# A change to a kernel

A Trainium2 kernel in raw Bass. Each change is traced through the code before it is run; then its result is given, and at the end why.

## The inputs

The reference program's inputs, by name, type and shape:

~~~text
x: float32 [2, 256, 128]
ctx_1024: float32 [2, 512, 128]
mask_1x1xSxS2_ik0: int32 [1, 1, 256, 512]
L0_attn_in_proj_weight: float32 [384, 128]
L0_attn_in_proj_bias: float32 [384]
L0_attn_rel_pos_keys: float32 [33, 128]
L0_attn_out_w: float32 [128, 128]
L0_attn_out_b: float32 [128]
L0_xattn_wq: float32 [128, 128]
L0_xattn_bq: float32 [128]
L0_xattn_wk: float32 [128, 128]
L0_xattn_bk: float32 [128]
L0_xattn_wv: float32 [128, 128]
L0_xattn_bv: float32 [128]
L0_xattn_wo: float32 [128, 128]
L0_xattn_bo: float32 [128]
L0_ffn_gate_w: float32 [128, 8]
L0_ffn_gate_b: float32 [8]
L0_ffn_w1: float32 [8, 128, 512]
L0_ffn_b1: float32 [8, 512]
L0_ffn_w2: float32 [8, 512, 128]
L0_ffn_b2: float32 [8, 128]
L0_ffn_ws1: float32 [128, 512]
L0_ffn_bs1: float32 [512]
L0_ffn_ws2: float32 [512, 128]
L0_ffn_bs2: float32 [128]
~~~

## The kernel

This version passes the check below. Parts that the changes do not touch are left out, as marked.

~~~python
from contextlib import ExitStack
import concourse.bass as bass
from concourse import mybir
F32 = mybir.dt.float32
F32R = mybir.dt.float32r
BF16 = mybir.dt.bfloat16
I32 = mybir.dt.int32
U32 = mybir.dt.uint32
ALU = mybir.AluOpType
ACT = mybir.ActivationFunctionType
AX = mybir.AxisListType
P = 128
B = 2
S = 256
SK = 512
H = 16
D = P // H
NT = B * S // P
QT = S // P
KT = SK // P
E = 8
EX = E + 1
HID = 512
HC = HID // P
GH = 4
NG = H // GH
QROWS = 32
KROWS = 2 + 3 * D
VROWS = 16
STEPS = B * NG
LN_EPS = 1e-5
HEAD_SCALE = float(D) ** -0.5
NEG = -1e9
LOWEST = -3.0e38
WARM = 32
KEEP = (8, 2, 3, 4, 2, 6, 3, 2, 6)
SPLIT_FROM = 4
IN_STEPS = 15
REL = 16
PROJ_W = 4 * P
ROW = {}
_at = 0
for _name, _n in (("in_b", 3 * P), ("rel", 3 * D), ("out_b", P), ("bq", P), ("bv", P), ("bo", P),
                  ("gate_b", E), ("iota", E), ("e", 4), ("minus_half", 4)):
    ROW[_name] = (_at, _at + _n)
    _at += _n
ROW_N = _at
COL = {}
_at = 0
for _name, _n in (("ident", P), ("out_w", P), ("wq", P), ("wo", P), ("gate_w", E), ("b1", EX * HC), ("bk", 1)):
    COL[_name] = (_at, _at + _n)
    _at += _n
COL_N = _at
def decoder_layer(nc, x_t_w, x_tok, ctx_w, cols, rows, b2_rows, mask, w1, w2, heads, weights, out):
    with ExitStack() as ctx:
        def sb(name, shape, dt=F32):
            return ctx.enter_context(nc.sbuf_tensor(name, shape, dt))
        def sem(name):
            return ctx.enter_context(nc.semaphore(name))
        def views(region, *shapes):
            out, at = [], 0
            for shape in shapes:
                n = 1
                for k in shape:
                    n *= k
                v = region[:, at:at + n]
                names = "abcd"[:len(shape)]
                if len(shape) > 1:
                    v = v.rearrange(f"p ({' '.join(names)}) -> p {' '.join(names)}", **dict(zip(names, shape)))
                out.append(v)
                at += n
            assert at <= region.shape[1]
            return out
        region_p = sb("region_p", [P, 2 * GH * KT * S])
        region_m = sb("region_m", [P, QT * SK + B * PROJ_W])
        region_n = sb("region_n", [P, QT * SK])
        region_x = sb("region_x", [P, B * S + PROJ_W])
        region_j = sb("region_j", [P, 4 * SK // 2])
        region_b = sb("region_b", [P, NT * P])
        region_t = sb("region_t", [P, NT * P])
        [xw] = views(region_x, (B * S + PROJ_W,))
        kf, kh_, kl_, cw, qkkv, prod, xtok = views(
            region_p, (B * SK,), (B * SK,), (B * SK,), (B * SK + 2 * P,),
            (NT, PROJ_W), (B, B, QT * P),
            (NT, P))
        kh, kl = kh_.bitcast(F32R), kl_.bitcast(F32R)
        col = sb("col", [P, COL_N])
        row = sb("row", [P, ROW_N])
        b2r = sb("b2r", [EX, P])
        msk, bias_qkkv = views(region_m, (QT, SK), (B, PROJ_W))
        msk = msk.bitcast(I32)
        w1s = sb("w1s", [P, EX, HID])
        w2s = sb("w2s", [P, EX, HC, P])
        def rw(name):
            return row[:, ROW[name][0]:ROW[name][1]]
        def cl(name):
            return col[:, COL[name][0]:COL[name][1]]
# ... lines 98 to 135 left out
        att2, ot = views(region_x, (NT, P), (2, S))
        [att2_t, comb_t] = views(region_t, (S,), (S,))
        x2, x2_t = views(region_n, (NT, P), (B, S))
        logit = sb("logit", [P, NT, E])
# ... lines 140 to 146 left out
        hot = sb("hot", [P, NT, E])
        comb = sb("comb", [P, NT, EX])
        hs, acc, fin = views(region_m, (4, S), (B, S), (NT, P))
        spare = sb("spare", [P, HID], F32R)
# ... lines 151 to 158 left out
        chunk += [kx[:, NG - 1, g, SK:SK + HID] for g in range(GH)]
        chunk += [qm_t[:, :, :].rearrange("p k n -> p (k n)"), spare[:, :]]
        order = [E] + list(range(E))
        w_high, w_low = chunk[0::2], chunk[1::2]
        cb = pt[:, 0:4, :].rearrange("p s n -> p (s n)").rearrange("p (b e n) -> p b e n", b=B, e=E)
        bank = [ctx.enter_context(nc.psum_tensor(f"bank{i}", [P, 512], F32)) for i in range(8)]
        turn = bank[7]
        in_row, in_xw, in_cw, in_col = sem("in_row"), sem("in_xw"), sem("in_cw"), sem("in_col")
        in_x, in_mask, in_w1, in_w2, in_b2 = sem("in_x"), sem("in_mask"), sem("in_w1"), sem("in_w2"), sem("in_b2")
        ones_ready, in_ones, heads_done, kx_rows, out_done = sem("ones_ready"), sem("in_ones"), sem("heads_done"), sem("kx_rows"), sem("out_done")
        qkv_ready, qkv_taken = sem("qkv_ready"), sem("qkv_taken")
        sd_ready, se_ready = sem("sd_ready"), sem("se_ready")
        gone_ready, qx_pad = sem("gone_ready"), sem("qx_pad")
        wh_ready, wl_ready, x2t_ready, x2l_ready = (
            sem("wh_ready"), sem("wl_ready"), sem("x2t_ready"), sem("x2l_ready"))
        comb_stored = sem("comb_stored")
        cb_ready = [sem(f"cb_ready{j}") for j in range(E // 2)]
        high_by_v, high_by_a, low_by_v, low_by_g = sem("high_by_v"), sem("high_by_a"), sem("low_by_v"), sem("low_by_g")
        mul_done = sem("mul_done")
        att_ready = sem("att_ready")
        var_ready, rstd_ready = sem("var_ready"), sem("rstd_ready")
        x1_ready, xb_ready, x1b_ready = sem("x1_ready"), sem("xb_ready"), sem("x1b_ready")
        kt_ready, kt_taken = sem("kt_ready"), sem("kt_taken")
        v_ready, v_taken = sem("v_ready"), sem("v_taken")
        kx_zero_v, kx_zero_g, kx_zero_a, vx_pad = sem("kx_zero_v"), sem("kx_zero_g"), sem("kx_zero_a"), sem("vx_pad")
        kl_ready, identb_ready = sem("kl_ready"), sem("identb_ready")
        mbias_ready, mt_ready, mt_taken = sem("mbias_ready"), sem("mt_ready"), sem("mt_taken")
        qx_ready, qxt_ready, qxt_taken = sem("qx_ready"), sem("qxt_ready"), sem("qxt_taken")
        turn_full, turn_free = sem("turn_full"), sem("turn_free")
        s_ready, max_done, negmax_ready = sem("s_ready"), sem("max_done"), sem("negmax_ready")
        st_ready, exp_done = sem("st_ready"), sem("exp_done")
        pv_ready, pv_taken, pv_zero = sem("pv_ready"), sem("pv_taken"), sem("pv_zero")
        x2_ready, comb_ready = sem("x2_ready"), sem("comb_ready")
        gap_ready, e2_ready = sem("gap_ready"), sem("e2_ready")
        up_ready, gelu_done, down_done, acc_done = sem("up_ready"), sem("gelu_done"), sem("down_done"), sem("acc_done")
        fin_ready = sem("fin_ready")
        warm_ready = sem("warm_ready")
        v_chain, g_chain = sem("v_chain"), sem("g_chain")
        inside = {(0, 2): "att_t1", (1, 0): "out_w1", (1, 3): "x1_t1", (2, 0): "q1", (2, 2): "qt2", (2, 3): "qt3",
                  (3, 0): "o0", (6, 0): "att2_t0", (6, 1): "wo0", (7, 0): "x2_t0", (7, 1): "gate0", (7, 3): "o6"}
        for i in range(3, STEPS):
            inside[i, 2] = f"o{i - 2}"
        turns = ["att_t0", "out_w0", "x1_t0", "q0", "qm0"]
        for i in range(STEPS):
            turns += [inside[i, g] for g in range(GH) if (i, g) in inside]
            if i + 1 < STEPS:
                turns.append(f"qm{i + 1}")
        later = {1: "o7", 3: "att2_t1", 6: "wo1", 8: "b20", 10: "x2_t1", 13: "gate1", 18: "comb_t1",
                 38: "fin0", 44: "b21"}
        turns += ["comb_t0"] + [later[u] for u in sorted(later)] + ["fin1"]
        taken = {u + 4: what for u, what in later.items()}
        turn_no = {what: k for k, what in enumerate(turns)}
        def full(what):
            return turn_no[what] + 1
        UNITS = B * EX * HC
        AHEAD = 4
        block = ctx.enter_context(nc.Block())
        def score_bank(n):
            return bank[(0, 1, 4, 5)[n % 4]] if n < 2 * GH else bank[n % 2]
        @block.sync
        def _(sp):
            sp.dma_start(xw[:, :], x_t_w).then_inc(in_xw, 16)
            sp.dma_start(cw[:, :], ctx_w).then_inc(in_cw, 16)
            sp.dma_start(col[:, :], cols).then_inc(in_col, 16)
            sp.dma_start(xtok[:, :, :], x_tok).then_inc(in_x, 16)
            sp.dma_start(msk[:, :, :], mask).then_inc(in_mask, 16)
            sp.wait_ge(ones_ready, 1)
            sp.wait_ge(kx_zero_v, 1)
            sp.wait_ge(kx_zero_a, 1)
            sp.wait_ge(kx_zero_g, 1)
            for g in range(GH):
                sp.dma_start(kx[32 * g:32 * g + 2, :, g, :].bitcast(F32),
                             ones[0:2, :].unsqueeze(1).broadcast_to([2, NG, B * SK])).then_inc(in_ones, 16)
            parts = heads.rearrange("h d j n -> (h d) j n")
            sp.wait_ge(kt_taken, 4)
            for j in (0, 2):
                sp.dma_start(parts[:, j, :], kh_[:, :]).then_inc(heads_done, 16)
            sp.wait_ge(kl_ready, 1)
            sp.dma_start(parts[:, 1, :], kl_[:, :]).then_inc(heads_done, 16)
            sp.wait_ge(heads_done, 16 * 3)
            for g in range(GH):
                sp.dma_start(kx[32 * g + 2:32 * g + KROWS, :, g, :].bitcast(F32),
                             heads.rearrange("(a g) d j n -> g (d j) a n", g=GH)[g]).then_inc(kx_rows, 16)
            sp.dma_start(w1s[:, :, :], w1).then_inc(in_w1, 16)
            sp.dma_start(b2r[:, :], b2_rows).then_inc(in_b2, 16)
            sp.dma_start(w2s[:, :, :, :], w2).then_inc(in_w2, 16)
            for b in range(B):
                sp.wait_ge(turn_free, full(f"comb_t{b}"))
                sp.dma_start(weights[b], comb_t[0:E, 0:S]).then_inc(comb_stored, 16)
                sp.wait_ge(comb_stored, 16 * (b + 1))
                sp.wait_ge(pv_ready, STEPS - 1)
                for e in range(0, E, 2):
                    if b:
                        sp.wait_ge(mul_done, e + 2)
                    sp.dma_start(cb[:, b, e:e + 2, :].rearrange("p e n -> p (e n)"),
                                 weights[b, e:e + 2, :].rearrange("e n -> (e n)").unsqueeze(0)
                                 .broadcast_to([P, 2 * S])).then_inc(cb_ready[e // 2], 16)
            for b in range(B):
                sp.wait_ge(fin_ready, b + 1)
                sp.dma_start(out[b].rearrange("(t p) d -> p t d", p=P), fin[:, 2 * b:2 * b + 2, :])\
                    .then_inc(out_done, 16)
            sp.wait_ge(out_done, 16 * B)
        @block.gpsimd
        def _(pool):
            pool.memset(ones[0:2, :], 1.0).then_inc(ones_ready, 1)
            pool.memset(kx[:, 2:4, :, :].bitcast(F32), 0.0).then_inc(kx_zero_g, 1)
            pool.wait_ge(in_row, 16)
            pool.wait_ge(in_x, 16)
            pool.tensor_tensor(xb[:, :, :], xtok[:, :, :], rw("out_b").unsqueeze(1).broadcast_to([P, NT, P]),
                               ALU.add).then_inc(xb_ready, 1)
            pool.wait_ge(in_mask, 16)
            pool.tensor_scalar(gone[:, :, :], msk[:, :, :], 0.0, None, ALU.is_equal).then_inc(gone_ready, 1)
            pool.wait_ge(kt_taken, 4)
            pool.tensor_tensor(kl[:, :], kf[:, :], kh[:, :].bitcast(F32), ALU.subtract).then_inc(kl_ready, 1)
            pool.memset(qx[:, :, :, 0:2], 0.0).then_inc(qx_pad, 1)
            pool.memset(qx[:, :, :, 2 + 3 * D:QROWS], 0.0).then_inc(qx_pad, 1)
            pool.memset(vx[:, :, :, D:D + 1], 1.0).then_inc(vx_pad, 1)
            pool.memset(vx[:, :, :, D + 1:VROWS], 0.0).then_inc(vx_pad, 1)
            pool.memset(comb[:, :, E:EX], 1.0).then_inc(vx_pad, 1)
            def inv_sqrt(k, t0):
                pool.wait_ge(var_ready, k)
                pool.tensor_tensor(rstd[:, t0:t0 + 2], vare[:, t0:t0 + 2], rw("minus_half")[:, 0:2], ALU.pow)\
                    .then_inc(rstd_ready, 1)
            def router_exp(b):
                pool.wait_ge(gap_ready, b + 1)
                pool.tensor_tensor(e2[:, 2 * b:2 * b + 2], rw("e")[:, 0:2], gap[:, 2 * b:2 * b + 2], ALU.pow)\
                    .then_inc(e2_ready, 1)
            def weights_low(m):
                pool.wait_ge(wh_ready, m + 1)
                src = w1s[:, order[m // 2], :] if m % 2 == 0 else \
                    w2s[:, order[m // 2], :, :].rearrange("p c n -> p (c n)")
                pool.tensor_tensor(w_low[m], src, w_high[m].bitcast(F32), ALU.subtract).then_inc(wl_ready, 1)
            inv_sqrt(1, 0)
            inv_sqrt(2, 2)
            pool.wait_ge(x1_ready, 2)
            pool.tensor_tensor(x1b[:, :, :], x1[:, :, :], rw("bo").unsqueeze(1).broadcast_to([P, NT, P]),
                               ALU.add).then_inc(x1b_ready, 1)
            for m in range(IN_STEPS):
                weights_low(m)
                if m == 10:
                    inv_sqrt(3, 0)
                if m == 13:
                    router_exp(0)
            for u in range(UNITS):
                if u % 2 == 0:
                    pool.wait_ge(high_by_v, u // 2 + 1)
                    if u >= 4:
                        pool.wait_ge(down_done, u - 3)
                    pool.tensor_tensor(h_low[:, u % 4, :], hs[:, u % 4, :], h_high[:, u % 4, :].bitcast(F32),
                                       ALU.subtract).then_inc(low_by_g, 1)
                if u == 11:
                    inv_sqrt(4, 2)
                if u in (13, 14, 15):
                    weights_low(2 + u)
                if u == 17:
                    router_exp(1)
                if u == 43:
                    inv_sqrt(5, 0)
            inv_sqrt(6, 2)
        @block.scalar
        def _(act):
            act.dma_start(row[:, :], rows).then_inc(in_row, 16)
            act.wait_ge(kx_zero_v, 1)
            act.activation(kx[:, 1, :, :], kx[:, 0, :, :].bitcast(F32), ACT.Copy).then_inc(kx_zero_a, 1)
            act.wait_ge(in_col, 16)
            for b in range(B):
                act.wait_ge(kt_ready, b + 1)
                act.activation(kf[:, b * SK:(b + 1) * SK], bank[4 + b][:, :], ACT.Identity, bias=cl("bk"))\
                    .then_inc(kt_taken, 1)
                act.activation(kh[:, b * SK:(b + 1) * SK], bank[4 + b][:, :], ACT.Identity, bias=cl("bk"))\
                    .then_inc(kt_taken, 1)
            def self_exp(t):
                act.wait_ge(sd_ready, t + 1)
                act.activation(se[:, t, :, :], sd[:, t, :, :], ACT.Exp, scale=HEAD_SCALE).then_inc(se_ready, 1)
            def take(what, dst, src):
                act.wait_ge(turn_full, full(what))
                act.activation(dst, src, ACT.Copy).then_inc(turn_free, 1)
            def weights_high(m):
                src = w1s[:, order[m // 2], :] if m % 2 == 0 else \
                    w2s[:, order[m // 2], :, :].rearrange("p c n -> p (c n)")
                act.activation(w_high[m], src, ACT.Copy).then_inc(wh_ready, 1)
            def take_x2(b):
                act.wait_ge(turn_full, full(f"x2_t{b}"))
                act.activation(x2_t[:, b, :], turn[:, 0:S], ACT.Copy).then_inc(x2t_ready, 1)
                act.activation(x2h[:, b, :], turn[:, 0:S], ACT.Copy).then_inc(turn_free, 1)
            def unit_high(u):
                act.wait_ge(gelu_done, u + 1)
                if u >= 4:
                    act.wait_ge(down_done, u - 3)
                act.activation(h_high[:, u % 4, :], hs[:, u % 4, :], ACT.Copy).then_inc(high_by_a, 1)
            def take_values(i):
                if i >= 2:
                    act.wait_ge(turn_full, full(f"o{i - 2}"))
                act.wait_ge(pv_ready, i + 1)
                act.activation(ot[:, i % 2, :], bank[6][:, 0:S], ACT.Copy).then_inc(pv_taken, 1)
            self_exp(0)
            take("att_t0", att_t[:, 0:S], turn[:, 0:S])
            for half in range(2):
                act.wait_ge(mt_ready, half + 1)
                act.activation(mbias_t[:, 2 * half:2 * half + 2, :].rearrange("p k q -> p (k q)"),
                               bank[1 + 2 * half][:, :], ACT.Copy).then_inc(mt_taken, 1)
            take("x1_t0", x1_t[:, 0:S], turn[:, 0:S])
            self_exp(1)
            for pair in range(2):
                act.wait_ge(qxt_ready, pair + 1)
                act.activation(qx_t[:, 2 * pair:2 * pair + 2, 0:S],
                               bank[2 + pair][:, :].rearrange("p (a q) -> p a q", a=2), ACT.Copy)\
                    .then_inc(qxt_taken, 1)
            for i in range(STEPS):
                for g in range(GH):
                    n = GH * i + g
                    act.wait_ge(st_ready, n + 1)
                    if i >= 2:
                        act.wait_ge(pv_ready, i - 1)
                    pair = 2 + 2 * (n % 2)
                    for j in range(2):
                        act.activation(pt[:, n % (2 * GH), 512 * j:512 * j + 512], bank[pair + j][:, :], ACT.Exp)\
                            .then_inc(exp_done, 1)
                    if g == 0 and i >= 2:
                        take_values(i - 2)
                    what = inside.get((i, g))
                    if what == "att_t1":
                        take(what, att_t[:, S:2 * S], turn[:, 0:S])
                    if what == "x1_t1":
                        take(what, x1_t[:, S:2 * S], turn[:, 0:S])
                    if what in ("qt2", "qt3"):
                        pair = int(what[2]) - 2
                        take(what, qx_t[:, 2 * pair:2 * pair + 2, S:2 * S],
                             turn[:, :].rearrange("p (a q) -> p a q", a=2))
                    if what == "att2_t0":
                        take(what, att2_t[:, :], turn[:, 0:S])
                    if what == "x2_t0":
                        take_x2(0)
                    m = GH * (i - SPLIT_FROM) + g
                    if m == 0:
                        act.wait_ge(in_w1, 16)
                        act.wait_ge(in_w2, 16)
                    if 0 <= m < IN_STEPS:
                        weights_high(m)
                    if (i, g) == (STEPS - 1, 2):
                        take_values(STEPS - 2)
            for u in range(UNITS):
                e, hc = order[u // HC % EX], u % HC
                act.wait_ge(up_ready, u + 1)
                if u >= 4:
                    act.wait_ge(low_by_v if u % 2 else low_by_g, (u - 4) // 2 + 1)
                act.activation(hs[:, u % 4, :], bank[u % 4][:, 0:S], ACT.Gelu,
                               bias=col[:, COL["b1"][0] + e * HC + hc:COL["b1"][0] + e * HC + hc + 1])\
                    .then_inc(gelu_done, 1)
                if u % 2 == 0 and u:
                    unit_high(u - 1)
                if u == 0:
                    take("comb_t0", comb_t[0:EX, :], turn[0:EX, 0:S])
                if u == 1:
                    take_values(STEPS - 1)
                what = taken.get(u)
                if what == "att2_t1":
                    take(what, att2_t[:, :], turn[:, 0:S])
                if what == "x2_t1":
                    take_x2(1)
                if what == "comb_t1":
                    act.wait_ge(comb_stored, 16)
                    take(what, comb_t[0:EX, :], turn[0:EX, 0:S])
                if u in (11, 12, 13):
                    weights_high(4 + u)
            unit_high(UNITS - 1)
        @block.tensor
        def _(pe):
            def turn_begin(what):
                if turn_no[what]:
                    pe.wait_ge(turn_free, turn_no[what])
            pe.wait_ge(warm_ready, 1)
            for k in range(WARM):
                pe.matmul(turn[:, 0:P], ident_b[:, :], ident_b[:, :], start=True, stop=True)
            def keep_clock(n, into):
                for k in range(n):
                    pe.matmul(into[:, 0:P], ident, ident, start=True, stop=True)
            pe.wait_ge(in_xw, 16)
            for t in range(NT):
                pe.matmul(bank[t][:, :], xw[:, t * P:(t + 1) * P], xw[:, B * S:B * S + PROJ_W],
                          start=True, stop=True).then_inc(qkv_ready, 1)
            pe.wait_ge(in_cw, 16)
            for b in range(B):
                pe.matmul(bank[4 + b][:, :], cw[:, B * SK:B * SK + P], cw[:, b * SK:(b + 1) * SK],
                          start=True, stop=True).then_inc(kt_ready, 1)
            for b in range(B):
                if b == 1:
                    pe.wait_ge(qkv_taken, 1)
                for k in range(KT):
                    mm = pe.matmul(bank[6 * (1 - b)][:, k * P:(k + 1) * P],
                                   cw[:, (b * KT + k) * P:(b * KT + k + 1) * P],
                                   cw[:, B * SK + P:B * SK + 2 * P], start=True, stop=True)
                mm.then_inc(v_ready, 1)
            def masks_t():
                pe.wait_ge(mbias_ready, QT)
                pe.wait_ge(qkv_taken, NT)
                for half in range(2):
                    for k in range(2):
                        for q in range(QT):
                            kt = 2 * half + k
                            mm = pe.transpose(bank[1 + 2 * half][:, (k * QT + q) * P:(k * QT + q + 1) * P],
                                              mbias[:, q, kt * P:(kt + 1) * P], ident)
                    mm.then_inc(mt_ready, 1)
            def turn_tiles(what, src, b):
                turn_begin(what)
                for q in range(QT):
                    mm = pe.transpose(turn[:, q * P:(q + 1) * P], src[:, 2 * b + q, :], ident)
                mm.then_inc(turn_full, 1)
            def turn_product(what, lhs, rhs, n):
                turn_begin(what)
                for q in range(QT):
                    mm = pe.matmul(turn[:, q * P:q * P + n], lhs[:, q * P:(q + 1) * P], rhs, start=True, stop=True)
                mm.then_inc(turn_full, 1)
            def parts_t(dst, b, pair, done):
                for a2 in range(2):
                    for q in range(QT):
                        a = 2 * pair + a2
                        mm = pe.transpose(dst[:, (a2 * QT + q) * P:(a2 * QT + q + 1) * P],
                                          qx[:, 2 * b + q, GH * a:GH * a + GH, :], ident)
                mm.then_inc(done, 1)
            def issue(what):
                b = int(what[-1])
# ... lines 481 to 528 left out
            def scores(i, g):
                b, a = i // NG, i % NG
                for q in range(QT):
                    n = 2 * (GH * i + g) + q
                    behind = 4 if n < 2 * GH else 2
                    if n >= behind:
                        pe.wait_ge(max_done, n - behind + 1)
                    pe.matmul(score_bank(n)[:, :], qx_t[:, a, (2 * b + q) * P:(2 * b + q + 1) * P],
                              kx[:, a, g, b * SK:(b + 1) * SK], start=True, stop=True).then_inc(s_ready, 1)
            def turn_negmax(i):
                b, a = i // NG, i % NG
                pe.wait_ge(negmax_ready, i + 1)
                turn_begin(f"qm{i}")
                for q in range(QT):
                    mm = pe.transpose(turn[:, q * P:(q + 1) * P], qx[:, 2 * b + q, GH * a:GH * a + GH, :], ident)
                mm.then_inc(turn_full, 1)
            def scores_t(i, g):
# ... lines 546 to 551 left out
                for j in range(2):
# ... lines 553 to 555 left out
                    for k in range(2):
                        at = b * SK + (2 * j + k) * P
                        mm = pe.matmul(bank[pair + j][:, k * S:(k + 1) * S], kx[:, a, g, at:at + P],
                                       qm_t[:, i % 2, :], start=False, stop=(k == 1), skip_group_check=True)
                mm.then_inc(st_ready, 1)
            def values(i):
                b, a = i // NG, i % NG
                pe.wait_ge(exp_done, 2 * GH * (i + 1))
                if i == 0:
                    pe.wait_ge(v_taken, 2)
                    pe.wait_ge(vx_pad, 3)
                    pe.wait_ge(pv_zero, 1)
                if i >= 1:
                    pe.wait_ge(pv_taken, i)
                for k in range(KT):
                    for g in range(GH):
                        mm = pe.matmul(bank[6][32 * g:32 * g + VROWS, 0:S], vx[:, b * KT + k, GH * a + g, :],
                                       pt[:, (GH * i + g) % (2 * GH), k * S:(k + 1) * S],
                                       start=(k == 0), stop=(k == KT - 1))
                mm.then_inc(pv_ready, 1)
            def turn_out(i):
                pe.wait_ge(pv_taken, i + 1)
                turn_begin(f"o{i}")
                for q in range(QT):
                    mm = pe.transpose(turn[:, q * P:(q + 1) * P], ot[:, i % 2, q * P:(q + 1) * P], ident)
                mm.then_inc(turn_full, 1)
# ... lines 582 to 591 left out
            turn_negmax(0)
            for i in range(STEPS):
                for g in range(GH):
                    if i + 1 < STEPS:
                        if i + 1 == NG and g == 0:
                            pe.wait_ge(turn_free, full("qt3"))
                        scores(i + 1, g)
                    scores_t(i, g)
                    if (i, g) in inside:
                        issue(inside[i, g])
                    if (i, g) == (STEPS - 1, 1):
                        values(i - 1)
                if 1 <= i < STEPS - 1:
                    values(i - 1)
                if i + 1 < STEPS:
                    turn_negmax(i + 1)
            def up(u):
                b, o, hc = u // (EX * HC), u // HC % EX, u % HC
                if u >= 4:
                    pe.wait_ge(gelu_done, u - 3)
                if hc == 0 and b == 0:
                    pe.wait_ge(wl_ready, 2 * o + 1)
                if u % (EX * HC) == 0:
                    pe.wait_ge(turn_free, full(f"x2_t{b}"))
                    pe.wait_ge(x2l_ready, b + 1)
                w = slice(hc * P, (hc + 1) * P)
                for k, (lhs, rhs) in enumerate(((w_high, x2h), (w_high, x2l), (w_low, x2h))):
                    mm = pe.matmul(bank[u % 4][:, 0:S], lhs[2 * o][:, w], rhs[:, b, :], start=(k == 0), stop=(k == 2))
                mm.then_inc(up_ready, 1)
            def down(u):
                b, o, hc = u // (EX * HC), u // HC % EX, u % HC
                n = u // HC
                if hc == 0 and b == 0:
                    pe.wait_ge(wl_ready, 2 * o + 2)
                if hc == 0 and n >= 3:
                    pe.wait_ge(mul_done, n - 2)
                if n == 2 and hc == 0:
                    pe.wait_ge(pv_taken, STEPS)
                pe.wait_ge(high_by_a if u % 2 else high_by_v, u // 2 + 1)
                w = slice(hc * P, (hc + 1) * P)
                for k, (lhs, rhs) in enumerate(((w_high, h_high), (w_low, h_high), (w_high, h_low))):
                    if k == 2:
                        pe.wait_ge(low_by_v if u % 2 else low_by_g, u // 2 + 1)
                    mm = pe.matmul(bank[4 + n % 3][:, 0:S], lhs[2 * o + 1][:, w], rhs[:, u % 4, :],
                                   start=(hc == 0 and k == 0), stop=(hc == HC - 1 and k == 2))
                mm.then_inc(down_done, 1)
            def turn_comb(b):
                pe.wait_ge(comb_ready, b + 1)
                turn_begin(f"comb_t{b}")
                for q in range(QT):
                    mm = pe.transpose(turn[0:EX, q * P:(q + 1) * P], comb[:, 2 * b + q, :], ident)
                mm.then_inc(turn_full, 1)
            def turn_b2(b):
                pe.wait_ge(turn_free, full(f"comb_t{b}"))
                turn_begin(f"b2{b}")
                pe.matmul(turn[:, 0:S], b2r[:, :], comb_t[0:EX, :], start=True, stop=True).then_inc(turn_full, 1)
            def turn_fin(b):
                pe.wait_ge(acc_done, EX * (b + 1))
                turn_begin(f"fin{b}")
                for q in range(QT):
                    mm = pe.transpose(turn[:, q * P:(q + 1) * P], acc[:, b, q * P:(q + 1) * P], ident)
                mm.then_inc(turn_full, 1)
            pe.wait_ge(max_done, 2 * GH * STEPS)
            pe.wait_ge(in_b2, 16)
            up(0)
            up(1)
            turn_comb(0)
            values(STEPS - 1)
            up(2)
            up(3)
            for u in range(UNITS):
                down(u)
                what = later.get(u, "")
                if what.startswith("comb_t"):
                    turn_comb(1)
                elif what.startswith("b2"):
                    turn_b2(int(what[-1]))
                elif what.startswith("fin"):
                    turn_fin(0)
                elif what:
                    issue(what)
                if u + AHEAD < UNITS:
                    up(u + AHEAD)
            turn_fin(1)
        @block.vector
        def _(dve):
            chain = [0]
            def link(ins):
                chain[0] += 1
                ins.then_inc(v_chain, 1)
                dve.wait_ge(v_chain, chain[0])
            def note(ins):
                chain[0] += 1
                ins.then_inc(v_chain, 1)
                return chain[0]
            dve.memset(ident_b[:, :], 0.0).then_inc(warm_ready, 1)
            dve.memset(kx[:, 0, :, :].bitcast(F32), 0.0).then_inc(kx_zero_v, 1)
            dve.wait_ge(in_row, 16)
            in_b, rel = rw("in_b"), rw("rel").rearrange("p (r d) -> p r d", r=3)
            for s in range(B):
                dve.tensor_copy(bias_qkkv[:, s, 0:P], in_b[:, 0:P]).then_inc(v_chain, 1)
                dve.tensor_copy(bias_qkkv[:, s, 3 * P:4 * P], in_b[:, 2 * P:3 * P]).then_inc(v_chain, 1)
                for t in range(B):
                    dve.tensor_tensor(bias_qkkv[:, s, (1 + t) * P:(2 + t) * P].rearrange("p (h d) -> p h d", h=H),
                                      in_b[:, P:2 * P].rearrange("p (h d) -> p h d", h=H),
                                      rel[:, s - t + 1, :].unsqueeze(1).broadcast_to([P, H, D]),
                                      ALU.add).then_inc(v_chain, 1)
                chain[0] += 4
            dve.wait_ge(v_chain, chain[0])
            def sum_qkkv(t):
                dve.wait_ge(qkv_ready, t + 1)
                dve.tensor_tensor(qkkv[:, t, :], bank[t][:, :], bias_qkkv[:, t // QT, :], ALU.add)\
                    .then_inc(qkv_taken, 1)
            for t in range(NT):
                sum_qkkv(t)
            dve.wait_ge(qkv_taken, NT)
            def self_scores(t):
                for s in range(B):
                    dve.tensor_tensor(prod[:, t, s, :].rearrange("p (q n) -> p q n", q=QT),
                                      qkkv[:, 2 * t:2 * t + 2, 0:P],
# ... lines 712 to 720 left out
            def self_probs(t):
                dve.wait_ge(se_ready, t + 1)
                link(dve.tensor_tensor(ssum[:, t, :], se[:, t, 0, :], se[:, t, 1, :], ALU.add))
                link(dve.reciprocal(srec[:, t, :], ssum[:, t, :]))
                dve.tensor_tensor(sp_[:, t, :, :], se[:, t, :, :],
                                  srec[:, t, :].unsqueeze(1).broadcast_to([P, B, QT * H]), ALU.mult)\
                    .then_inc(v_chain, 1)
                chain[0] += 1
            def self_values(t):
                dve.wait_ge(v_chain, chain[0])
                for s in range(B):
                    dve.tensor_tensor(prod[:, t, s, :].rearrange("p (q h d) -> p q h d", q=QT, h=H),
                                      qkkv[:, 2 * s:2 * s + 2, 3 * P:4 * P].rearrange("p q (h d) -> p q h d", h=H),
                                      sp_[:, t, s, :].rearrange("p (q h) -> p q h", q=QT).unsqueeze(3)
                                      .broadcast_to([P, QT, H, D]), ALU.mult).then_inc(v_chain, 1)
                chain[0] += 2
                dve.wait_ge(v_chain, chain[0])
                dve.tensor_tensor(att[:, 2 * t:2 * t + 2, :].rearrange("p q n -> p (q n)"),
                                  prod[:, t, 0, :], prod[:, t, 1, :], ALU.add).then_inc(att_ready, 1)
# ... lines 740 to 752 left out
            def context_values(b):
                dve.wait_ge(v_ready, b + 1)
                dve.tensor_tensor(vx[:, b * KT:(b + 1) * KT, :, 0:D],
                                  bank[6 * (1 - b)][:, :].rearrange("p (k h d) -> p k h d", k=KT, h=H),
                                  rw("bv").rearrange("p (h d) -> p h d", h=H).unsqueeze(1)
                                  .broadcast_to([P, KT, H, D]), ALU.add).then_inc(v_taken, 1)
            def norm(k, b, dst, done, src=None):
                for q in range(QT):
                    dve.bn_stats(stats[:, 2 * b + q, :], src[:, q, :] if src is not None else res[:, 2 * b + q, :]).then_inc(v_chain, 1)
                chain[0] += 2
                dve.wait_ge(v_chain, chain[0])
                for q in range(QT):
                    dve.bn_aggr(mv[:, 2 * b + q, :], stats[:, 2 * b + q, :]).then_inc(v_chain, 1)
                chain[0] += 2
                dve.wait_ge(v_chain, chain[0])
                dve.tensor_scalar(vare[:, 2 * b:2 * b + 2], mv[:, 2 * b:2 * b + 2, 1], LN_EPS, None, ALU.add)\
                    .then_inc(var_ready, 1)
            def norm_end(k, b, dst, done, src=None):
                dve.wait_ge(rstd_ready, k)
                for q in range(QT):
                    t = 2 * b + q
                    ins = dve.tensor_scalar(dst[:, t, :], src[:, q, :] if src is not None else res[:, t, :], mv[:, t, 0:1], rstd[:, t:t + 1],
                                            ALU.subtract, ALU.mult)
                    if q == 0:
                        ins.then_inc(v_chain, 1)
                        chain[0] += 1
                ins.then_inc(done, 1)
            def residual(b):
                dve.wait_ge(turn_full, full(f"out_w{b}"))
                dve.wait_ge(xb_ready, 1)
                dve.tensor_tensor(res[:, 2 * b:2 * b + 2, :], turn[:, 0:S].rearrange("p (q n) -> p q n", q=QT),
                                  xb[:, 2 * b:2 * b + 2, :], ALU.add).then_inc(turn_free, 1)
# ... lines 785 to 817 left out
            def row_max(i, g):
                b, a = i // NG, i % NG
                for q in range(QT):
                    n = 2 * (GH * i + g) + q
                    dve.wait_ge(s_ready, n + 1)
                    if n >= 4:
                        dve.wait_ge(max_done, n - 3)
                    h = GH * a + g
                    dve.tensor_tensor_reduce(junk[:, n % 4, :], score_bank(n)[:, :], mbias[:, q, :], 1.0, LOWEST,
                                             ALU.add, ALU.max, rowmax[:, 2 * b + q, h:h + 1]).then_inc(max_done, 1)
# ... lines 828 to 845 left out
            def take_negmax(i):
                dve.wait_ge(turn_full, full(f"qm{i}"))
                if i >= 2:
                    dve.wait_ge(st_ready, GH * (i - 1))
                dve.tensor_copy(qm_t[:, i % 2, :], turn[:, 0:S]).then_inc(turn_free, 1)
            def take_out(i):
                b, a = i // NG, i % NG
                dve.wait_ge(turn_full, full(f"o{i}"))
                o = turn[:, 0:S].rearrange("p (q g r) -> p q g r", q=QT, g=GH)
                link(dve.reciprocal(orec[:, :, :].unsqueeze(3), o[:, :, :, D:D + 1]))
                dst = att2[:, 2 * b:2 * b + 2, a * GH * D:(a + 1) * GH * D].rearrange("p q (g d) -> p q g d", g=GH)
                dve.tensor_tensor(dst, o[:, :, :, 0:D], orec[:, :, :].unsqueeze(3).broadcast_to([P, QT, GH, D]),
                                  ALU.mult).then_inc(turn_free, 1)
            def after_attention(b):
                dve.wait_ge(turn_full, full(f"wo{b}"))
                dve.wait_ge(x1b_ready, 1)
                dve.tensor_tensor(res[:, 2 * b:2 * b + 2, :], turn[:, 0:S].rearrange("p (q n) -> p q n", q=QT),
                                  x1b[:, 2 * b:2 * b + 2, :], ALU.add).then_inc(turn_free, 1)
                dve.wait_ge(turn_free, full(f"wo{b}"))
                norm(3 + b, b, x2, x2_ready)
            def x2_low(b):
                dve.wait_ge(x2t_ready, b + 1)
                dve.wait_ge(turn_free, full(f"x2_t{b}"))
                dve.tensor_tensor(x2l[:, b, :], x2_t[:, b, :], x2h[:, b, :].bitcast(F32), ALU.subtract)\
                    .then_inc(x2l_ready, 1)
            def router(b):
                two = slice(2 * b, 2 * b + 2)
                dve.wait_ge(turn_full, full(f"gate{b}"))
                dve.tensor_tensor(logit[:, two, :], turn[:, 0:S].rearrange("p (q n) -> p q n", q=QT)[:, :, 0:E],
                                  rw("gate_b").unsqueeze(1).broadcast_to([P, QT, E]), ALU.add).then_inc(turn_free, 1)
                dve.wait_ge(turn_free, full(f"gate{b}"))
                for t in range(2 * b, 2 * b + 2):
                    link(dve.max(top[:, t, :], logit[:, t, :]))
                    link(dve.max_index(topi[:, t, :], top[:, t, :], logit[:, t, :]))
                dve.tensor_copy(topf[:, two, :], topi[:, two, 0:2]).then_inc(v_chain, 1)
                chain[0] += 1
                dve.tensor_tensor(gap[:, two], top[:, two, 1], top[:, two, 0], ALU.subtract).then_inc(gap_ready, 1)
            def router_end(b):
                two = slice(2 * b, 2 * b + 2)
                dve.wait_ge(e2_ready, b + 1)
                link(dve.tensor_scalar(den[:, two], e2[:, two], 1.0, None, ALU.add))
                link(dve.reciprocal(gw[:, two, 0], den[:, two]))
                link(dve.tensor_tensor(gw[:, two, 1], e2[:, two], gw[:, two, 0], ALU.mult))
                for t in range(2 * b, 2 * b + 2):
                    link(dve.tensor_scalar(hot[:, t, :], rw("iota"), topf[:, t, 0:1], gw[:, t, 0:1],
                                           ALU.is_equal, ALU.mult))
                    link(dve.tensor_scalar(comb[:, t, 0:E], rw("iota"), topf[:, t, 1:2], gw[:, t, 1:2],
                                           ALU.is_equal, ALU.mult))
                    ins = dve.tensor_tensor(comb[:, t, 0:E], comb[:, t, 0:E], hot[:, t, :], ALU.add)
                    if t == 2 * b:
                        link(ins)
                ins.then_inc(comb_ready, 1)
                dve.wait_ge(comb_ready, b + 1)
            def acc_bias(b):
                dve.wait_ge(turn_full, full(f"b2{b}"))
                dve.wait_ge(acc_done, acc_no[0])
                dve.tensor_tensor(acc[:, b, :], turn[:, 0:S], acc[:, b, :], ALU.add).then_inc(turn_free, 1)
                dve.wait_ge(turn_free, full(f"b2{b}"))
                dve.engine_nop().then_inc(acc_done, 1)
                acc_no[0] += 1
            acc_no = [0]
            def accumulate(n):
                b, o = n // EX, n % EX
                dve.wait_ge(down_done, HC * (n + 1))
                src = bank[4 + n % 3][:, 0:S]
                if o == 0:
                    dve.tensor_tensor(acc[:, b, :], src, x2_t[:, b, :], ALU.add).then_inc(mul_done, 1)
                else:
                    if o % 2:
                        dve.wait_ge(cb_ready[o // 2], 16 * (b + 1))
                    if acc_no[0]:
                        dve.wait_ge(acc_done, acc_no[0])
                    dve.tensor_tensor(tmp[:, :], src, cb[:, b, order[o], :], ALU.mult).then_inc(mul_done, 1)
            def accumulate_end(n):
                b, o = n // EX, n % EX
                dve.wait_ge(mul_done, n + 1)
                if o == 0:
                    return
                dve.wait_ge(acc_done, acc_no[0])
                dve.tensor_tensor(acc[:, b, :], tmp[:, :], acc[:, b, :], ALU.add).then_inc(acc_done, 1)
                acc_no[0] += 1
            def unit_parts(u):
                if u >= 4:
                    dve.wait_ge(down_done, u - 3)
                if u % 2 == 0:
                    dve.wait_ge(gelu_done, u + 1)
                    dve.tensor_copy(h_high[:, u % 4, :], hs[:, u % 4, :]).then_inc(high_by_v, 1)
                else:
                    dve.wait_ge(high_by_a, u // 2 + 1)
                    dve.tensor_tensor(h_low[:, u % 4, :], hs[:, u % 4, :], h_high[:, u % 4, :].bitcast(F32),
                                      ALU.subtract).then_inc(low_by_v, 1)
            def last_norm(b):
                dve.wait_ge(turn_full, full(f"fin{b}"))
                norm(5 + b, b, fin, fin_ready, turn[:, 0:S].rearrange("p (q n) -> p q n", q=QT))
            def last_norm_end(b):
                norm_end(5 + b, b, fin, fin_ready, turn[:, 0:S].rearrange("p (q n) -> p q n", q=QT))
                dve.wait_ge(fin_ready, b + 1)
                dve.engine_nop().then_inc(turn_free, 1)
            dve.wait_ge(mbias_ready, QT)
            for g in range(GH):
                row_max(0, g)
            neg_max(0)
            take_negmax(0)
            for i in range(STEPS):
                for g in range(GH):
                    if i + 1 < STEPS:
                        row_max(i + 1, g)
                    what = inside.get((i, g - 1), "")
                    if (i, g) == (1, 0):
                        context_values(0)
                        dve.wait_ge(v_taken, 2)
                        dve.memset(bank[6][:, 0:S], 0.0).then_inc(pv_zero, 1)
                    if what == "out_w1":
                        residual(1)
                        dve.wait_ge(turn_free, full("out_w1"))
                        norm(2, 1, x1, x1_ready)
                    if (i, g) == (1, 2):
                        norm_end(2, 1, x1, x1_ready)
                    if what == "q1":
                        split_q(1)
                    if what.startswith("o") and what[1:].isdigit():
                        take_out(int(what[1:]))
                    if what == "wo0":
                        after_attention(0)
                    if (i, g) == (7, 0):
                        norm_end(3, 0, x2, x2_ready)
                    if what == "gate0":
                        x2_low(0)
                        router(0)
                        router_end(0)
                if i + 1 < STEPS:
                    neg_max(i + 1)
                    take_negmax(i + 1)
            take_out(6)
            for u in range(UNITS):
                unit_parts(u)
                what = taken.get(u)
                if what == "o7":
                    take_out(7)
                if what == "wo1":
                    after_attention(1)
                if u == 12:
                    norm_end(4, 1, x2, x2_ready)
                if what in ("b20", "b21"):
                    acc_bias(int(what[-1]))
                if what == "gate1":
                    x2_low(1)
                    router(1)
                if u == 19:
                    router_end(1)
                if what == "fin0":
                    last_norm(0)
                if u == 44:
                    last_norm_end(0)
                if u % HC == 3 and u >= 7:
                    accumulate(u // HC - 1)
                if u % HC == 0 and u >= 8:
                    accumulate_end(u // HC - 2)
            accumulate_end(B * EX - 2)
            accumulate(B * EX - 1)
            accumulate_end(B * EX - 1)
            last_norm(1)
            last_norm_end(1)
_OUT = ((B, S, P), "float32")
def kernel(**inputs):
    import numpy as np
    import concourse.bacc as bacc
    from concourse.bass_utils import run_bass_kernel_spmd
    def a(name):
        return np.asarray(inputs[name])
    x, c = a("x"), a("ctx_1024")
    w = a("L0_attn_in_proj_weight").T
    arrays = {
        "x_t_w": np.concatenate([x.reshape(B * S, P).T, w[:, 0:2 * P], w[:, P:3 * P]], axis=1),
        "x_tok": x.reshape(NT, P, P).transpose(1, 0, 2),
        "ctx_w": np.concatenate([c.reshape(B * SK, P).T, a("L0_xattn_wk").T, a("L0_xattn_wv").T], axis=1),
        "cols": np.concatenate([
            np.eye(P, dtype=np.float32), a("L0_attn_out_w").T, a("L0_xattn_wq").T, a("L0_xattn_wo").T,
            a("L0_ffn_gate_w"), a("L0_ffn_b1").reshape(E * HC, P).T, a("L0_ffn_bs1").reshape(HC, P).T,
            a("L0_xattn_bk").reshape(P, 1)], axis=1),
        "rows": np.concatenate([
            a("L0_attn_in_proj_bias"), a("L0_attn_rel_pos_keys")[REL - 1:REL + 2, 0:D].reshape(-1),
            a("L0_attn_out_b"), a("L0_xattn_bq"), a("L0_xattn_bv"), a("L0_xattn_bo"), a("L0_ffn_gate_b"),
            np.arange(E, dtype=np.float32), np.full(4, np.e, np.float32), np.full(4, -0.5, np.float32)])[None, :],
        "b2_rows": np.concatenate([a("L0_ffn_b2"), a("L0_ffn_bs2")[None, :]], axis=0),
        "mask": a("mask_1x1xSxS2_ik0").reshape(QT, P, SK).transpose(1, 0, 2),
        "w1": np.concatenate([a("L0_ffn_w1"), a("L0_ffn_ws1")[None]], axis=0).transpose(1, 0, 2),
        "w2": np.concatenate([a("L0_ffn_w2"), a("L0_ffn_ws2")[None]], axis=0)
              .reshape(EX, HC, P, P).transpose(2, 0, 1, 3),
    }
    arrays = {k: np.ascontiguousarray(v) for k, v in arrays.items()}
    nc = bacc.Bacc("TRN2", target_bir_lowering=False, num_devices=1)
    aps = {k: nc.dram_tensor(k, v.shape, mybir.dt.from_np(v.dtype), kind="ExternalInput").ap()
           for k, v in arrays.items()}
    aps["rows"] = aps["rows"].broadcast_to([P, ROW_N])
    y = nc.dram_tensor("y", _OUT[0], F32, kind="ExternalOutput").ap()
    heads = nc.dram_tensor("heads", (H, D, 3, B * SK), F32, kind="Internal").ap()
    weights = nc.dram_tensor("weights", (B, E, S), F32, kind="Internal").ap()
    decoder_layer(nc, *aps.values(), heads, weights, y)
    r = run_bass_kernel_spmd(nc, [arrays], core_ids=[0])
    return r.results[0]["y"]
~~~

## The check

Each version is built for the chip and then run in the instruction-level simulator with its race detector on. The run must end, and the outputs must be finite and agree with the reference within bounds. A version can fail by a data race, a semaphore race, a deadlock, NaN or inf, wrong values, a read of memory that it has not written, or a refusal by the build. The simulator fills memory that was never written with NaN and refuses most reads of bytes that still belong to an earlier tile.

## Change 1, to the kernel above

~~~diff
--- before.py
+++ after.py
@@ -35,6 +35,8 @@
 WARM = 32
 KEEP = (8, 2, 3, 4, 2, 6, 3, 2, 6)
 SPLIT_FROM = 4
+LAG = 4
+AHEAD = 4
 IN_STEPS = 15
 REL = 16
 PROJ_W = 4 * P
@@ -206,12 +208,12 @@
         later = {1: "o7", 3: "att2_t1", 6: "wo1", 8: "b20", 10: "x2_t1", 13: "gate1", 18: "comb_t1",
                  38: "fin0", 44: "b21"}
         turns += ["comb_t0"] + [later[u] for u in sorted(later)] + ["fin1"]
-        taken = {u + 4: what for u, what in later.items()}
+        taken = {u + AHEAD: what for u, what in later.items()}
+        at = {what: u for u, what in taken.items()}
         turn_no = {what: k for k, what in enumerate(turns)}
         def full(what):
             return turn_no[what] + 1
         UNITS = B * EX * HC
-        AHEAD = 4
         block = ctx.enter_context(nc.Block())
         def score_bank(n):
             return bank[(0, 1, 4, 5)[n % 4]] if n < 2 * GH else bank[n % 2]
@@ -306,13 +308,13 @@
                         pool.wait_ge(down_done, u - 3)
                     pool.tensor_tensor(h_low[:, u % 4, :], hs[:, u % 4, :], h_high[:, u % 4, :].bitcast(F32),
                                        ALU.subtract).then_inc(low_by_g, 1)
-                if u == 11:
+                if u == at["wo1"] + 1:
                     inv_sqrt(4, 2)
                 if u in (13, 14, 15):
                     weights_low(2 + u)
-                if u == 17:
+                if u == at["gate1"]:
                     router_exp(1)
-                if u == 43:
+                if u == at["fin0"] + 1:
                     inv_sqrt(5, 0)
             inv_sqrt(6, 2)
         @block.scalar
@@ -407,10 +409,9 @@
                     .then_inc(gelu_done, 1)
                 if u % 2 == 0 and u:
                     unit_high(u - 1)
-                if u == 0:
-                    take("comb_t0", comb_t[0:EX, :], turn[0:EX, 0:S])
                 if u == 1:
                     take_values(STEPS - 1)
+                    take("comb_t0", comb_t[0:EX, :], turn[0:EX, 0:S])
                 what = taken.get(u)
                 if what == "att2_t1":
                     take(what, att2_t[:, :], turn[:, 0:S])
@@ -653,12 +654,12 @@
                 mm.then_inc(turn_full, 1)
             pe.wait_ge(max_done, 2 * GH * STEPS)
             pe.wait_ge(in_b2, 16)
-            up(0)
-            up(1)
+            for u in range(3):
+                up(u)
+            values(STEPS - 1)
             turn_comb(0)
-            values(STEPS - 1)
-            up(2)
-            up(3)
+            for u in range(3, AHEAD):
+                up(u)
             for u in range(UNITS):
                 down(u)
                 what = later.get(u, "")
@@ -984,26 +985,27 @@
                     take_out(7)
                 if what == "wo1":
                     after_attention(1)
-                if u == 12:
+                if u == at["wo1"] + 3:
                     norm_end(4, 1, x2, x2_ready)
                 if what in ("b20", "b21"):
                     acc_bias(int(what[-1]))
                 if what == "gate1":
                     x2_low(1)
                     router(1)
-                if u == 19:
+                if u == at["gate1"] + 2:
                     router_end(1)
                 if what == "fin0":
                     last_norm(0)
-                if u == 44:
+                if u == at["fin0"] + 2:
                     last_norm_end(0)
-                if u % HC == 3 and u >= 7:
-                    accumulate(u // HC - 1)
-                if u % HC == 0 and u >= 8:
-                    accumulate_end(u // HC - 2)
-            accumulate_end(B * EX - 2)
-            accumulate(B * EX - 1)
-            accumulate_end(B * EX - 1)
+                if u % HC == LAG % HC and u >= HC + LAG:
+                    accumulate((u - HC - LAG) // HC)
+                if u % HC == (LAG + 1) % HC and u >= HC + LAG + 1:
+                    accumulate_end((u - HC - LAG - 1) // HC)
+            done = (UNITS - HC - LAG - 1) // HC
+            for n in range(done + (0 if (UNITS - 1) % HC == LAG % HC else 1), B * EX):
+                accumulate(n)
+                accumulate_end(n)
             last_norm(1)
             last_norm_end(1)
 _OUT = ((B, S, P), "float32")
~~~

### Trace

1. The diff, hunk by hunk.
- New module constants `LAG = 4`, `AHEAD = 4`; the local `AHEAD = 4` goes, value unchanged.
- `taken` uses `AHEAD`; new dict `at` maps a turn name to its unit.
- Pool: units 11, 17, 43 become `at["wo1"] + 1`, `at["gate1"]`, `at["fin0"] + 1`.
- ScalarE: `take("comb_t0", ...)` moves from u = 0 to u = 1, after `take_values(STEPS - 1)`; touches `turn`, `comb_t`, `turn_full`, `turn_free`, `pv_ready`, bank 6.
- TensorE: the order becomes up(0), up(1), up(2), values(7), turn_comb(0), up(3).
- VectorE: `norm_end(4, ...)`, `router_end(1)`, `last_norm_end(0)` take units from `at`; `accumulate` and `accumulate_end` are rescheduled by `LAG`; a new tail loop. Touches banks 4 to 6, `acc`, `tmp`, `x2`, `mul_done`, `acc_done`, `down_done`, `x2_ready`.

2. Values. `taken` = {5: o7, 7: att2_t1, 10: wo1, 12: b20, 14: x2_t1, 17: gate1, 22: comb_t1, 42: fin0, 48: b21}. So `at["wo1"]` = 10, `at["gate1"]` = 17, `at["fin0"]` = 42. Pool units are 11, 17, 43, as before. On VectorE `router_end(1)` stays at 19 and `last_norm_end(0)` at 44, while `norm_end(4, ...)` moves from 12 to 13. Is `at` shadowed? The `at` in `views` and in `scores_t` is local to those functions, so the dict is intact. UNITS = 2·9·4 = 72.

3. The TensorE and ScalarE reorder. up(2) writes bank 2 earlier, before values(7). Does anything still read bank 2? The Exp activations of step 7 read banks 2 to 5, and up(2) previously stood behind `pe.wait_ge(exp_done, 2 * GH * (i + 1))` inside values(7), with value 64. Now only `pe.wait_ge(max_done, 2 * GH * STEPS)` and up(0)'s waits precede it.

4. Following that removed wait. n = 28..31 use `pair` = 2, 4, 2, 4, so bank 2 is last read by Exp n = 30, j = 0. up(0) waits `wl_ready >= 1`, `turn_free >= full("x2_t0")` and `x2l_ready >= 1`. `take_x2(0)` sits after n = 28 on ScalarE, which is too early. The turn `o6` at (7, 3) waits `pv_taken >= 7`; `take_values(6)` runs at (7, 2), after both Exp of n = 30 on the ScalarE queue. The Trainium skill's page "PSUM — Partial Sum Buffer" states that this queue is strict FIFO. `issue` is left out, so whether `o6` reaches `turn_out` is not printed, and whether the detector takes the later increment as covering the Exp read cannot be settled. This remains a possible conflict, not a shown one.

5. Cycle test for the reorder. ScalarE at u = 1: gelu(1), `unit_high` not called, `take_values(7)` waits `turn_full >= full("o5")` and `pv_ready >= 8`, then the take of comb_t0. TensorE issues values(7) and then turn_comb(0) in the same order. turn_comb(0) needs `turn_free` from `take_out(6)`, which VectorE runs before its unit loop. up(3) has no gelu wait. down(0) needs `high_by_v >= 1`, from gelu(0). No cycle forms here.

6. The new `accumulate` schedule. `u % 4 == 0 and u >= 8` gives `accumulate((u - 8) // 4)`, so n runs at u = 4n + 8 (before: 4n + 7). `accumulate_end(n)` runs at u = 4n + 9 (before: 4n + 8). TensorE's down(4n), n ≥ 3, waits `mul_done >= n - 2`, given by accumulate(n − 3) at VectorE unit 4n − 4. That unit needs `down_done >= 4n - 7` and, in accumulate, 4n − 8. Both precede down(4n), so the three-bank rotation keeps its guard and does not block.

7. `acc_bias(0)` at u = 12. Within a unit it precedes `accumulate`. By then accumulate(0) ran at u = 8 and `accumulate_end(0)` at u = 9 waited `mul_done >= 1`, so `acc[:, 0, :]` is written and ordered. `acc_no` is 0, then 1. accumulate(1) at u = 12 follows, waits `cb_ready[0] >= 16` and `acc_done >= 1`. The sums only change order.

8. `norm_end(4, ...)` at u = 13. It raises `x2_ready` to 2. Its consumer is the turn `x2_t1`, issued after down(10) and before up(14); the wait lies in the omitted `issue`. VectorE unit 13 needs `down_done >= 10` and `high_by_a >= 7`, from `unit_high(13)`.

9. Where is `unit_high(13)` issued? `if u % 2 == 0 and u: unit_high(u - 1)` places it at ScalarE u = 14, after gelu(14), which waits `act.wait_ge(up_ready, u + 1)` = 15, i.e. up(14). In the TensorE loop, u = 10 runs down(10), `issue("x2_t1")`, then up(14). The transpose of `x2` for batch 1 reads what `norm_end(4, ...)` writes. If `issue` waits `x2_ready >= 2`, the chain is: x2_t1 waits norm_end at VectorE unit 13, which stands after `unit_parts(13)` waiting `high_by_a >= 7`, which waits up(14), which stands behind x2_t1. The printed lines increment `x2_ready` only in `norm_end` and show no wait on it, and the passing version needs that read ordered; at u = 12 the unit needed only gelu(12), from up(12), issued earlier. With the wait in place, this is a cycle on every schedule.

10. `fin0`. turn_fin(0) after down(38) waits `acc_done >= 9`: eight `accumulate_end` increments (o = 1..8) plus `acc_bias(0)`. `accumulate_end(8)` now runs at VectorE u = 41 (before: 40). `unit_parts(41)` waits `high_by_a >= 21`, from `unit_high(41)` at ScalarE u = 42, after gelu(42) waiting `up_ready >= 43`. TensorE at u = 38 runs down(38), `turn_fin(0)`, then up(42). So turn_fin(0) waits VectorE unit 41, which waits up(42), which stands behind turn_fin(0). Every line of this cycle is printed; the eighth end cannot come sooner, since `acc_done` is at most 8 before u = 41. This hang is certain even if step 9's did not occur.

11. The tail. In the loop accumulate reaches n = 15 at u = 68, its end at u = 69. `done` = 63 // 4 = 15; 71 % 4 = 3 ≠ 0, so the range is 16..17. Each n runs once, and `acc_done` would total 18, as `turn_fin(1)` requires. down(68) needs `mul_done >= 15`, from accumulate(14) at u = 64. The counts agree.

12. Weighing. Two wait cycles arise from moving VectorE work from an even unit to an odd one: the x2_t1 cycle at unit 13, resting partly on the omitted `issue`, and the fin0 cycle at unit 41, shown entirely by printed lines and certain on every schedule. The earlier bank 2 write of up(2) is only a possible conflict and appears covered through `pv_taken`. The forecast is a hang, most likely with TensorE stopped at x2_t1, otherwise at `pe.wait_ge(acc_done, 9)` in `turn_fin(0)`.

Verdict before the run: it deadlocks (chance of passing: 2 in 100).

### Result

The version deadlocked.

~~~text
DeadlockException: Deadlock detected!
simulate(): machine quiescent with 8 timeline(s) still parked — deadlock:
  Core 0: DVE waits for ACT, ACT waits for PE, PE waits for DVE.
  Core 0: DVE is stuck at I-2823 (TensorTensor, kernel.py:936): high_by_a (Sem130) is 6 and must be >= 7. ACT I-545 (Activation, kernel.py:350) would add 1, but comes 3 instructions after I-541, where ACT is stuck; 29 more instructions would add to it.
  Core 0: ACT is stuck at I-541 (EventSemaphore, just before kernel.py:407): up_ready (Sem170) is 14 and must be >= 15. PE I-1721 (Matmult, kernel.py:620) would add 1, but comes 5 instructions after I-1715, where PE is stuck; 57 more instructions would add to it.
  Core 0: PE is stuck at I-1715 (EventSemaphore, just before kernel.py:466): x2_ready (Sem166) is 1 and must be >= 2. DVE I-2826 (TensorScalarPtr, kernel.py:775) would add 1, but comes 2 instructions after I-2823, where DVE is stuck.
  Core 0: SP is stuck at I-87 (DMACopy, kernel.py:249): turn_free (Sem157) is 34 and must be >= 37. DVE I-2849 (TensorTensor, kernel.py:875) would add 1, but comes 17 instructions after I-2823, where DVE is stuck; 5 more instructions would add to it.
  Core 0: PL is stuck at I-183 (EventSemaphore, just before kernel.py:309): high_by_v (Sem129) is 7 and must be >= 8. DVE I-2832 (TensorCopy, kernel.py:933) would add 1, but comes 6 instructions after I-2823, where DVE is stuck; 28 more instructions would add to it.
~~~

## Trying a fix

Step 9 holds: PE at x2_ready 1 of 2, DVE at high_by_a 6 of 7 and ACT at up_ready 14 of 15 are its three waits. Unit 12 suits `norm_end(4, ...)`; step 10's fin0 cycle needs `turn_fin(0)` after up(42), hence key 39.

~~~diff
--- before.py
+++ after.py
@@ -207,5 +207,5 @@
                 turns.append(f"qm{i + 1}")
         later = {1: "o7", 3: "att2_t1", 6: "wo1", 8: "b20", 10: "x2_t1", 13: "gate1", 18: "comb_t1",
-                 38: "fin0", 44: "b21"}
+                 39: "fin0", 44: "b21"}
         turns += ["comb_t0"] + [later[u] for u in sorted(later)] + ["fin1"]
         taken = {u + AHEAD: what for u, what in later.items()}
@@ -986,5 +986,5 @@
                 if what == "wo1":
                     after_attention(1)
-                if u == at["wo1"] + 3:
+                if u == at["wo1"] + 2:
                     norm_end(4, 1, x2, x2_ready)
                 if what in ("b20", "b21"):
~~~

At unit 12 the norm needs only gelu(12). With key 39, up(42) precedes `turn_fin(0)`, so VectorE unit 41 can finish its ninth `acc_done` increment. `at["fin0"]` becomes 43, Pool's step 44 and the norm's end 45, which needs up(46), issued before `turn_b2(1)` at 44. `LAG` and the tail stay. The remaining risk is bank 2, written by up(2) earlier, whose order likely rests on `pv_taken`. Chance of passing: 85 in 100.

The patched version passed the check.

The run confirms that the two patched lines together end the hang in the simulator; it was not run on a chip. Neither hunk was tested alone. This cures the fault, giving up the change's +3 for `norm_end` and issuing fin0 one unit later. Moving `up(u + AHEAD)` ahead of the turns is another place, untested. "needs only gelu(12)" is false: unit 12 also waits `down_done >= 9` and `rstd_ready >= 4`. The bank 2 remark rests on left-out lines.

## Why change 1 failed

The deciding rule comes from the code and the message: a wait cannot be met by an increment queued behind a wait that depends on it. Before the change, units 12 and 40 held the moved steps; of the `up` calls they needed those up to up(12) and up(40), issued before the turns.

A chip would hang too (not run): the Trainium skill's page "Debugging Trainium Hangs" names unsatisfiable semaphore waits as a cause.

The trace in hindsight. Step 9 decided it. It rested on the left-out `issue`; the message confirms the wait on `x2_ready`.

Two uses of "only" are false, without effect on the outcome. Step 3, "only `pe.wait_ge(max_done, ...)` and up(0)'s waits precede it": `pe.wait_ge(in_b2, 16)` and the step loop's waits also precede up(2). Step 9, "needed only gelu(12)": unit 12 also waits `down_done >= 9`, and `norm_end` waits `rstd_ready >= 4`.

Step 7, "The sums only change order", is also inexact: the additions into `acc` keep their order, since `acc_bias(0)` at u = 12 precedes `accumulate_end(1)` both before the change (later in unit 12) and after it (unit 13), and `acc_bias(1)` at u = 48 precedes `accumulate_end(10)` in the same way.

Step 4's doubt about bank 2 is settled for the simulator alone: the patched version keeps up(2) before values(7). Step 10's cycle recounts correctly, but no run reached it.

To carry over. When a step is moved to a later unit of one engine's loop in a software pipeline, list the waits of every unit it now stands behind and follow each to its producer. Check that no such producer, and nothing that it waits for in turn, is queued behind an instruction that waits for the moved step, recounting with the lookahead distance.
